# A change to a kernel

A Trainium2 kernel in Tile for eight cores. Each change is traced through the code before it is run; then its result is given, and at the end why.

## The inputs

From the reference program:

~~~python
kernel_name = 'mk_adj_resnorm_d4_adj_r2_a10181'
~~~

The reference program's inputs, by name, type and shape, before any split over the cores:

~~~text
x: bfloat16 [128, 128, 128]
adj: bfloat16 [128, 128]
L0_gnn_edge_bias: bfloat16 [128, 128]
L0_gnn_gate_weight: bfloat16 [128, 1]
L0_gnn_bias_gate: bfloat16 [128, 1]
L0_gnn_out_edge_bias: bfloat16 [128, 128]
L0_gnn_out_gate_weight: bfloat16 [128, 1]
L0_gnn_out_bias_gate: bfloat16 [128, 1]
L0_gnn_loop_gate: bfloat16 [128, 1]
L1_gnn_Wg0: bfloat16 [128, 128]
L1_gnn_bg0: bfloat16 [128]
L1_gnn_Wg1: bfloat16 [128, 128]
L1_gnn_bg1: bfloat16 [128]
L1_gnn_Wih: bfloat16 [4, 512, 128]
L1_gnn_Whh: bfloat16 [4, 512, 128]
L1_gnn_bih: bfloat16 [4, 512]
L1_gnn_bhh: bfloat16 [4, 512]
L2_gnn_W1: bfloat16 [256, 128]
L2_gnn_b1: bfloat16 [256]
L2_gnn_g1: bfloat16 [256]
L2_gnn_be1: bfloat16 [256]
L2_gnn_W2: bfloat16 [128, 256]
L2_gnn_b2: bfloat16 [128]
L2_gnn_g2: bfloat16 [128]
L2_gnn_be2: bfloat16 [128]
L3_gnn_W: bfloat16 [128, 384]
~~~

## The kernel

This version passes the check below.

~~~python
from concourse import mybir
from concourse.masks import make_identity
from concourse.libnrt import ArmIdentity, get_dma_mask_from_physical
F32 = mybir.dt.float32
BF = mybir.dt.bfloat16
FP = mybir.dt.float16
AF = mybir.ActivationFunctionType
OP = mybir.AluOpType
AX = mybir.AxisListType
NB = 4
NS = 4
EPS = 1e-5
NEG = -1e30
def input_shard_spec():
    return {"x": (("core_a", "core_b", "hbm"), None, None)}
def _root_of(arm):
    chip = int(arm) - int(arm) % 8
    want = arm.logical - arm.logical % 8
    cores = [chip + k for k in range(8)]
    root = [k for k in cores if ArmIdentity(k, n=128).logical == want][0]
    return root, cores
def kernel(tc, ins, outs):
    nc = tc.nc
    PE, V, S, G = nc.tensor, nc.vector, nc.scalar, nc.gpsimd
    groups = [list(range(8))]
    def mm(out, lhsT, rhs, start=True, stop=True):
        return PE.matmul(out, lhsT, rhs, start=start, stop=stop)
    with tc.sbuf_pool(name="const", bufs=1) as cp, tc.sbuf_pool(name="work", bufs=2) as wp:
        def C(shape, dt, name):
            return cp.tile(shape, dt, name=name)
        def bc_mid(ap, n):
            return ap.unsqueeze(1).broadcast_to((ap.shape[0], n, ap.shape[1]))
        def bc_in(ap, n):
            return ap.unsqueeze(2).broadcast_to((ap.shape[0], ap.shape[1], n))
        nhalf = C([128, 16], F32, "nhalf")
        V.memset(nhalf[:], -0.5)
        warm = C([128, 1], F32, "warm")
        S.activation(warm[:], nhalf[:, 0:1], AF.Sigmoid)
        ident = C([128, 128], BF, "ident")
        make_identity(nc, ident[:])
        adj = C([128, 128], BF, "adj")
        nc.sync.dma_start(out=adj[:], in_=ins["adj"][:, :])
        xs = [C([128, NB, 128], BF, f"x{s}") for s in range(NS)]
        def load_x(s):
            nc.sync.dma_start(out=xs[s][:], in_=ins["x"][s * NB:(s + 1) * NB].rearrange("b n d -> n b d"))
        gw = C([128, 3], BF, "gw")
        gb = C([128, 3], BF, "gb")
        eb = C([128, 2, 128], BF, "eb")
        wg = C([128, 2, 128], BF, "wg")
        bg = C([128, 2, 128], BF, "bg")
        rsum = C([128, 128], BF, "rsum")
        V.memset(rsum[:], 0.0)
        V.memset(gb[:], 0.0)
        V.memset(bg[:], 0.0)
        ones = C([128, 1], BF, "ones")
        V.memset(ones[:], 1.0)
        load_x(0)
        nc.scalar.dma_start(out=gw[:, 0:1], in_=ins["L0_gnn_gate_weight"][:, :])
        nc.scalar.dma_start(out=gw[:, 1:2], in_=ins["L0_gnn_out_gate_weight"][:, :])
        nc.scalar.dma_start(out=gw[:, 2:3], in_=ins["L0_gnn_loop_gate"][:, :])
        G.dma_start(out=gb[:, 0:1], in_=ins["L0_gnn_bias_gate"][:, :])
        G.dma_start(out=gb[:, 1:2], in_=ins["L0_gnn_out_bias_gate"][:, :])
        nc.sync.dma_start(out=eb[:, 0, :], in_=ins["L0_gnn_edge_bias"][:, :])
        nc.sync.dma_start(out=eb[:, 1, :], in_=ins["L0_gnn_out_edge_bias"][:, :])
        load_x(1)
        nc.sync.dma_start(out=wg[:, 0, :], in_=ins["L1_gnn_Wg0"][:, :])
        nc.sync.dma_start(out=wg[:, 1, :], in_=ins["L1_gnn_Wg1"][:, :])
        load_x(2)
        load_x(3)
        lb = C([32, 128], BF, "lb")
        G.dma_start(out=bg[0:1, 0, :], in_=ins["L1_gnn_bg0"].rearrange("(o h) -> o h", o=1))
        G.dma_start(out=bg[0:1, 1, :], in_=ins["L1_gnn_bg1"].rearrange("(o h) -> o h", o=1))
        G.dma_start(out=lb[0:16, :], in_=ins["L1_gnn_bih"].rearrange("p (g h) -> (p g) h", h=128))
        G.dma_start(out=lb[16:32, :], in_=ins["L1_gnn_bhh"].rearrange("p (g h) -> (p g) h", h=128))
        wih = C([128, 4, 4, 128], BF, "wih")
        whh = C([128, 4, 4, 128], BF, "whh")
        nc.sync.dma_start_transpose(out=wih[:].rearrange("d p g h -> d (p g h)"), in_=ins["L1_gnn_Wih"].rearrange("p g h -> (p g) h"))
        nc.sync.dma_start_transpose(out=whh[:].rearrange("d p g h -> d (p g h)"), in_=ins["L1_gnn_Whh"].rearrange("p g h -> (p g) h"))
        w1 = C([128, 2, 128], BF, "w1")
        nc.sync.dma_start_transpose(out=w1[:].rearrange("d a h -> d (a h)"), in_=ins["L2_gnn_W1"][:, :])
        w2n = C([128, 2, 128], BF, "w2n")
        nc.sync.dma_start(out=w2n[:].rearrange("o a h -> o (a h)"), in_=ins["L2_gnn_W2"][:, :])
        bnp = C([128, 6], BF, "bnp")
        for i, nm in enumerate(("L2_gnn_g1", "L2_gnn_be1")):
            for a in range(2):
                nc.sync.dma_start(out=bnp[:, 2 * i + a:2 * i + a + 1], in_=ins[nm][a * 128:(a + 1) * 128].rearrange("(h o) -> h o", o=1))
        nc.sync.dma_start(out=bnp[:, 4:5], in_=ins["L2_gnn_g2"].rearrange("(h o) -> h o", o=1))
        nc.sync.dma_start(out=bnp[:, 5:6], in_=ins["L2_gnn_be2"].rearrange("(h o) -> h o", o=1))
        wa = C([128, 384], BF, "wa")
        nc.sync.dma_start(out=wa[:], in_=ins["L3_gnn_W"][:, :])
        identh = C([128, 128], FP, "identh")
        ainT = C([128, 128], BF, "ainT")
        aoutT = C([128, 128], BF, "aoutT")
        adjT = C([128, 128], BF, "adjT")
        ahatT = C([128, 128], BF, "ahatT")
        mskN = C([128, 128], BF, "mskN")
        mskT = C([128, 128], BF, "mskT")
        w2 = C([128, 2, 128], BF, "w2")
        lbias = C([128, 16], F32, "lbias")
        x1s = [C([128, NB, 128], BF, f"x1_{s}") for s in range(NS)]
        x2s = [C([128, NB, 128], BF, f"x2_{s}") for s in range(NS)]
        x3s = [C([128, NB, 128], BF, f"x3_{s}") for s in range(NS)]
        aggs = [C([128, NB * 128], BF, f"agg_{s}") for s in range(NS)]
        h2s = [C([128, NB, 128], BF, f"h2_{s}") for s in range(NS)]
        st1 = C([128, 2, NS, 6], F32, "st1")
        st2 = C([128, NS, 6], F32, "st2")
        rcv1 = C([128, 8, 2 * NS * 6], F32, "rcv1")
        rcv2 = C([128, 8, NS * 6], F32, "rcv2")
        qbd = C([128, 16, 4, 128], BF, "qbd")
        vaug = C([128, 16, 4, 33], BF, "vaug")
        selg = C([128, 4, 128], BF, "selg")
        hm = C([128, 4], F32, "hm")
        blk = C([128, 4], F32, "blk")
        mpad = [C([128, 128], BF, f"mpad{i}") for i in range(2)]
        def rsqrt(dst, src, n):
            G.tensor_scalar(dst, src, EPS, None, OP.add)
            G.tensor_tensor(dst, dst, nhalf[:, 0:n], OP.pow)
        def layernorm(dst, src, na):
            st = wp.tile([128, NB, 6], F32, name="ln_st", bufs=3)
            mv = wp.tile([128, NB, 2], F32, name="ln_mv", bufs=3)
            rs = wp.tile([128, NB], F32, name="ln_rs", bufs=3)
            for b in range(NB):
                V.bn_stats(st[:, b, :], src[:, b, :])
            for b in range(NB):
                V.bn_aggr(mv[:, b, :], st[:, b, :])
            rsqrt(rs[:], mv[:, :, 1], NB)
            if na:
                nm = wp.tile([128, NB], F32, name="ln_nm", bufs=3)
                V.scalar_tensor_tensor(nm[:], mv[:, :, 0], -1.0, rs[:], OP.mult, OP.mult)
            for b in range(NB):
                if b < na:
                    S.activation(dst[:, b, :], src[:, b, :], AF.Identity, bias=nm[:, b:b + 1], scale=rs[:, b:b + 1])
                else:
                    V.tensor_scalar(dst[:, b, :], src[:, b, :], mv[:, b, 0:1], rs[:, b:b + 1], OP.subtract, OP.mult)
        with tc.block(schedule_with_timeline_sim=True), tc.psum_pool(name="pg", bufs=5) as pg, tc.psum_pool(name="pw", bufs=3) as pw:
            def W():
                return pw.tile([128, 512], F32, name="w")
            def GT():
                return pg.tile([128, 512], F32, name="g")
            p0 = W()
            mm(p0[:, 0:128], adj[:], ident[:])
            V.tensor_copy(adjT[:], p0[:, 0:128])
            t0 = wp.tile([128, 128], F32, name="t0")
            t1 = wp.tile([128, 128], F32, name="t1")
            V.tensor_scalar(t1[:], adj[:], 0.0, None, OP.is_gt)
            V.scalar_tensor_tensor(t1[:], adj[:], 0.0, t1[:], OP.min, OP.add)
            V.tensor_scalar(t0[:], adjT[:], 0.0, None, OP.min)
            V.tensor_tensor(t0[:], t0[:], t0[:], OP.mult)
            V.scalar_tensor_tensor(ainT[:], adjT[:], 0.0, t0[:], OP.max, OP.add)
            V.tensor_tensor(aoutT[:], t1[:], adjT[:], OP.mult)
            def l0(s, na):
                x = xs[s]
                pt = W()
                for b in range(NB):
                    mm(pt[:, b * 128:(b + 1) * 128], x[:, b, :], ident[:])
                xT = wp.tile([128, 512], BF, name="xT")
                S.activation(xT[:], pt[:], AF.Copy)
                pz = W()
                for b in range(NB):
                    mm(pz[:, b * 3:b * 3 + 3], xT[:, b * 128:(b + 1) * 128], gw[:])
                z = wp.tile([128, NB, 3], F32, name="z")
                V.tensor_tensor(z[:], pz[:, 0:12].rearrange("p (b k) -> p b k", k=3), bc_mid(gb[:], NB), OP.add)
                sg = wp.tile([128, 3, NB], F32, name="sg")
                S.activation(sg[:].rearrange("p k b -> p b k"), z[:], AF.Sigmoid)
                yield
                xf = x[:].rearrange("p b d -> p (b d)")
                ph = []
                for k, w in ((0, ainT), (1, aoutT)):
                    t = GT()
                    mm(t[:], w[:], xf, True, False)
                    mm(t[:], ident[:], bc_mid(eb[:, k, :], NB), False, True)
                    ph.append(t)
                yield
                ms = [wp.tile([128, NB, 128], BF, name=f"ms{k}") for k in range(3)]
                G.tensor_tensor(ms[2][:], x[:], bc_in(sg[:, 2, :], 128), OP.mult)
                V.tensor_tensor(ms[0][:], ph[0][:].rearrange("p (b d) -> p b d", d=128), bc_in(sg[:, 0, :], 128), OP.mult)
                if na:
                    for b in range(NB):
                        S.activation(ms[1][:, b, :], ph[1][:, b * 128:(b + 1) * 128], AF.Copy, scale=sg[:, 1, b:b + 1])
                else:
                    V.tensor_tensor(ms[1][:], ph[1][:].rearrange("p (b d) -> p b d", d=128), bc_in(sg[:, 1, :], 128), OP.mult)
                sm = wp.tile([128, NB, 128], BF, name="sm")
                V.tensor_tensor(sm[:], ms[0][:], ms[1][:], OP.add)
                V.tensor_tensor(sm[:], sm[:], ms[2][:], OP.add)
                rx = wp.tile([128, NB, 128], BF, name="rx")
                V.scalar_tensor_tensor(rx[:], sm[:], 0.0, x[:], OP.max, OP.add)
                yield
                layernorm(x1s[s], rx, na)
                yield
            def gcn(s):
                x1 = x1s[s]
                pa = W()
                for b in range(NB):
                    mm(pa[:, b * 128:(b + 1) * 128], x1[:, b, :], adjT[:])
                yT = wp.tile([128, 512], BF, name="yT")
                S.activation(yT[:], pa[:], AF.Copy)
                yield
                pb = W()
                mm(pb[:], rsum[:], bc_mid(bg[:, 0, :], NB), True, False)
                for b in range(NB):
                    mm(pb[:, b * 128:(b + 1) * 128], yT[:, b * 128:(b + 1) * 128], wg[:, 0, :], False, b == NB - 1)
                h1 = wp.tile([128, NB, 128], BF, name="h1")
                S.activation(h1[:].rearrange("p b d -> p (b d)"), pb[:], AF.Relu)
                yield
                pc = W()
                for b in range(NB):
                    mm(pc[:, b * 128:(b + 1) * 128], h1[:, b, :], adjT[:])
                y2 = wp.tile([128, 512], BF, name="yT")
                S.activation(y2[:], pc[:], AF.Copy)
                yield
                pd = W()
                mm(pd[:], bg[:, 1, :], bc_mid(rsum[:], NB), True, False)
                mm(pd[:], wg[:, 1, :], y2[:], False, True)
                V.tensor_scalar(h2s[s][:].rearrange("p b d -> p (b d)"), pd[:], 0.0, None, OP.max)
                yield
            def step(q, p, xin, hprev, cprev, hout, n, nw):
                first = hprev is None
                tg = wp.tile([128, 2, 512], FP, name=f"tc{q}", bufs=2) if cprev is None else cprev
                sg = wp.tile([128, 3, 512], FP, name=f"sgm{q}", bufs=2)
                ps = {}
                order = (2, 0, 3) if first else (2, 0, 1, 3)
                for gi in order:
                    ps[gi] = GT()
                    mm(ps[gi][:, 0:n], wih[:, p - 1, gi, :], xin, True, first)
                if not first:
                    for gi in order:
                        mm(ps[gi][:, 0:n], whh[:, p - 1, gi, :], hprev, False, True)
                for gi in order:
                    dst = tg[:, 0, 0:n] if gi == 2 else sg[:, min(gi, 2), 0:n]
                    k = (p - 1) * 4 + gi
                    S.activation(dst, ps[gi][:, 0:n], AF.Tanh if gi == 2 else AF.Sigmoid, bias=lbias[:, k:k + 1])
                nt = wp.tile([128, 2, 512], FP, name=f"tc{q}", bufs=2)
                c = nt[:, 1, 0:n]
                if first:
                    mk = V.tensor_tensor(c, sg[:, 0, 0:n], tg[:, 0, 0:n], OP.mult)
                    if not marks:
                        marks.append(mk)
                else:
                    pr = wp.tile([128, 2, 512], FP, name=f"pr{q}", bufs=1)
                    V.tensor_tensor(pr[:, :, 0:n], sg[:, 0:2, 0:n], tg[:, :, 0:n], OP.mult)
                    V.tensor_tensor(c, pr[:, 0, 0:n], pr[:, 1, 0:n], OP.add)
                th = wp.tile([128, 512], FP, name=f"th{q}", bufs=2)
                S.activation(th[:, 0:n], c, AF.Tanh)
                if hout is None:
                    h = wp.tile([128, 512], FP, name=f"hh{q}", bufs=2)
                    V.tensor_tensor(h[:, 0:n], sg[:, 2, 0:n], th[:, 0:n], OP.mult)
                    return h[:, 0:n], nt
                V.tensor_tensor(hout, sg[:, 2, 0:n].rearrange("p (b w) -> p b w", w=nw), th[:, 0:n].rearrange("p (b w) -> p b w", w=nw), OP.mult)
                return None, None
            def lstm(q, chunks, hb):
                nb = NB * len(chunks)
                for i, s in enumerate(chunks):
                    step(q, 1, h2s[s][:], None, None, hb[:, i * NB:(i + 1) * NB, :], NB * 128, 128)
                    yield
                for p in range(2, 5):
                    nw = 128 // p
                    h, c = None, None
                    for j in range(p):
                        xin = hb[:, :, j:nw * p:p]
                        last = hb[:, :, p - 1:nw * p:p] if j == p - 1 else None
                        h, c = step(q, p, xin, h, c, last, nb * nw, nw)
                        yield
            def tail(s, hb, na):
                pr = GT()
                mm(pr[:], ident[:], x1s[s][:].rearrange("p b d -> p (b d)"), True, False)
                for b in range(NB):
                    mm(pr[:, b * 128:(b + 1) * 128], hb[:, b, :], identh[:], False, b == NB - 1)
                layernorm(x2s[s], pr[:].rearrange("p (b d) -> p b d", d=128), na)
                yield
                pa = W()
                for b in range(NB):
                    mm(pa[:, b * 128:(b + 1) * 128], x2s[s][:, b, :], ahatT[:])
                if na:
                    S.activation(aggs[s][:], pa[:], AF.Copy)
                else:
                    V.tensor_copy(aggs[s][:], pa[:])
                yield
                for a in range(2):
                    ph = W()
                    mm(ph[:], w1[:, a, :], aggs[s][:])
                    V.bn_stats(st1[:, a, s, :], ph[:])
                yield
            def prep_mid():
                pr = W()
                mm(pr[0:1, 0:128], ones[:, 0:1], adjT[:])
                V.tensor_copy(rsum[0:1, :], pr[0:1, 0:128])
                sel = wp.tile([32, 16], BF, name="sel")
                V.tensor_tensor(sel[:], ident[0:32, 0:16], ident[0:32, 16:32], OP.add)
                pl = W()
                mm(pl[:, 0:16], lb[:], sel[:])
                V.tensor_copy(lbias[:], pl[:, 0:16])
                yield
            marks = []
            def prep_late():
                while not marks:
                    yield
                with tc.issue_after(marks[0].ins):
                    yield from prep_late2()
            def prep_late2():
                V.tensor_copy(identh[:], ident[:])
                an = wp.tile([128, 128], F32, name="an")
                anT = wp.tile([128, 128], F32, name="anT")
                V.tensor_tensor(an[:], adj[:], ident[:], OP.add)
                V.tensor_tensor(anT[:], adjT[:], ident[:], OP.add)
                dg = wp.tile([128, 4], F32, name="dg")
                V.reduce_sum(dg[:, 0:1], an[:], axis=AX.X)
                V.reduce_sum(dg[:, 1:2], anT[:], axis=AX.X)
                tmp = wp.tile([128, 128], F32, name="tmpd")
                V.tensor_tensor(tmp[:], an[:], ident[:], OP.mult)
                V.reduce_sum(dg[:, 2:3], tmp[:], axis=AX.X)
                V.tensor_tensor(dg[:, 0:1], dg[:, 0:1], dg[:, 1:2], OP.add)
                V.tensor_tensor(dg[:, 0:1], dg[:, 0:1], dg[:, 2:3], OP.subtract)
                G.tensor_tensor(dg[:, 3:4], dg[:, 0:1], nhalf[:, 0:1], OP.pow)
                dd = wp.tile([128, 128], F32, name="dd")
                V.tensor_scalar(dd[:], ident[:], dg[:, 3:4], None, OP.mult)
                pp = W()
                mm(pp[:, 0:128], an[:], dd[:])
                V.tensor_scalar(ahatT[:], pp[:, 0:128], dg[:, 3:4], None, OP.mult)
                yield
                V.tensor_scalar(mskN[:], adj[:], 0.0, NEG, OP.is_equal, OP.mult)
                V.tensor_scalar(mskT[:], adjT[:], 0.0, NEG, OP.is_equal, OP.mult)
                for a in range(2):
                    pq = W()
                    mm(pq[:, 0:128], w2n[:, a, :], ident[:])
                    V.tensor_copy(w2[:, a, :], pq[:, 0:128])
                yield
                V.reduce_sum(blk[:], ident[:, 0:16].rearrange("p (b h) -> p b h", h=4), axis=AX.X)
                V.reduce_sum(hm[:], ident[:, 0:16].rearrange("p (b h) -> p h b", h=4), axis=AX.X)
                V.tensor_scalar(selg[:], bc_in(blk[:], 128), -1.0, None, OP.mult)
                yield
                G.memset(vaug[:, :, :, 32:33], 1.0)
                for t in mpad:
                    G.memset(t[:], 0.0)
                for g in range(NS):
                    G.memset(qbd[:, g * NB:(g + 1) * NB].rearrange("p b h i -> p (b h i)").bitcast(F32), 0.0)
                    yield
            def weave(gens, lag):
                live, rnd, todo = [], 0, list(gens)
                while live or todo:
                    if todo and rnd % lag == 0:
                        live.append(todo.pop(0))
                    for g in list(live):
                        if next(g, 0) == 0:
                            live.remove(g)
                    rnd += 1
                    yield
            def chain(*gens):
                for g in gens:
                    yield from g
            STREAMS = [[0, 2], [1, 3]]
            def stream(q):
                chunks = STREAMS[q]
                na = 2
                yield from weave([chain(l0(s, na), gcn(s)) for s in chunks], 1)
                hb = C([128, NB * len(chunks), 128], FP, f"hb_{q}")
                yield from lstm(q, chunks, hb)
                if q == 0:
                    V.tensor_copy(rcv1[:, 0, 0:1], hb[:, 0, 0:1])
                nt = 2
                yield from weave([tail(s, hb[:, i * NB:(i + 1) * NB, :], nt) for i, s in enumerate(chunks)], 1)
            jobs = [(0, stream(0)), (0, stream(1)), (1, prep_mid()), (9, prep_late())]
            live, rnd = [], 0
            while live or jobs:
                while jobs and jobs[0][0] <= rnd:
                    live.append(jobs.pop(0)[1])
                for g in list(live):
                    if next(g, 0) == 0:
                        live.remove(g)
                rnd += 1
        def exchange(st, nch, name):
            rcv = rcv1 if nch == 2 else rcv2
            with tc.collective(replica_groups=groups, shared_outs=[rcv[:]], sems=1) as cc:
                (sem,) = cc.sems
                inc = cc.remote_dma_broadcast_einops(rcv[:], st, remote_sem=sem, repeat="R p f -> S p R f")
                cc.wait_inc(sem, inc, acquire=[rcv[:]])
            mv = C([128, nch, 2], F32, name + "_mv")
            for a in range(nch):
                V.bn_aggr(mv[:, a, :], rcv[:, :, a * NS * 6:(a + 1) * NS * 6].rearrange("p r (s k) -> p r s k", k=6))
            var = C([128, nch], F32, name + "_v")
            rsqrt(var[:], mv[:, :, 1], nch)
            return mv, var
        def affine(mv, var, gam, bet, nch, name):
            sc = C([128, nch], F32, name + "_sc")
            sh = C([128, nch], F32, name + "_sh")
            V.tensor_tensor(sc[:], var[:], gam, OP.mult)
            V.tensor_tensor(sh[:], mv[:, :, 0], sc[:], OP.mult)
            V.tensor_tensor(sh[:], bet, sh[:], OP.subtract)
            return sc, sh
        def ln_stats(src, nb, tag):
            st = wp.tile([128, nb, 6], F32, name=f"{tag}_st", bufs=3)
            mv = wp.tile([128, nb, 2], F32, name=f"{tag}_mv", bufs=3)
            rs = wp.tile([128, nb], F32, name=f"{tag}_rs", bufs=3)
            for b in range(nb):
                V.bn_stats(st[:, b, :], src[:, b, :])
            for b in range(nb):
                V.bn_aggr(mv[:, b, :], st[:, b, :])
            rsqrt(rs[:], mv[:, :, 1], nb)
            return mv, rs
        V.tensor_copy(rcv2[:, 0, 0:1], st1[:, 0, NS - 1, 0:1])
        mv1, var1 = exchange(st1[:].rearrange("p a s k -> p (a s k)"), 2, "ex1")
        sc1, sh1 = affine(mv1, var1, bnp[:, 0:2], bnp[:, 2:4], 2, "af1")
        with tc.psum_pool(name="po", bufs=1, reuse_waits="tile") as po, tc.psum_pool(name="pw2", bufs=4, reuse_waits="tile") as pw2:
            outp = [po.tile([128, 512], F32, name=f"outp{s}") for s in range(NS)]
            with tc.block(schedule_with_timeline_sim=True):
                for s in range(NS):
                    hT = wp.tile([128, 2, 512], BF, name="hT", bufs=3)
                    for a in range(2):
                        ph = pw2.tile([128, 512], F32, name="w2p")
                        mm(ph[:], w1[:, a, :], aggs[s][:])
                        if a == 1 and s in (0, 2):
                            V.tensor_scalar(hT[:, a, :], ph[:], sc1[:, a:a + 1], sh1[:, a:a + 1], OP.mult, OP.add)
                            V.tensor_scalar(hT[:, a, :], hT[:, a, :], 0.0, None, OP.max)
                        else:
                            S.activation(hT[:, a, :], ph[:], AF.Relu, bias=sh1[:, a:a + 1], scale=sc1[:, a:a + 1])
                    for a in range(2):
                        mm(outp[s][:], w2[:, a, :], hT[:, a, :], a == 0, a == 1)
                    V.bn_stats(st2[:, s, :], outp[s][:])
            mv2, var2 = exchange(st2[:].rearrange("p s k -> p (s k)"), 1, "ex2")
            sc2, sh2 = affine(mv2, var2, bnp[:, 4:5], bnp[:, 5:6], 1, "af2")
            for s in range(NS):
                yb = wp.tile([128, 512], BF, name="yb")
                nv = 256 if s == 0 else 0
                S.activation(yb[:, nv:512], outp[s][:, nv:512], AF.Identity, bias=sh2[:, 0:1], scale=sc2[:, 0:1])
                if nv:
                    V.tensor_scalar(yb[:, 0:nv], outp[s][:, 0:nv], sc2[:, 0:1], sh2[:, 0:1], OP.mult, OP.add)
                pr = pw2.tile([128, 512], F32, name="w2p")
                mm(pr[:], ident[:], x2s[s][:].rearrange("p b d -> p (b d)"), True, False)
                for b in range(NB):
                    mm(pr[:, b * 128:(b + 1) * 128], yb[:, b * 128:(b + 1) * 128], ident[:], False, b == NB - 1)
                src = pr[:].rearrange("p (b d) -> p b d", d=128)
                mv, rs = ln_stats(src, NB, "lx")
                nm = wp.tile([128, NB], F32, name="lx_nm", bufs=3)
                V.scalar_tensor_tensor(nm[:], mv[:, :, 0], -1.0, rs[:], OP.mult, OP.mult)
                for b in range(NB):
                    if b < 2:
                        S.activation(x3s[s][:, b, :], src[:, b, :], AF.Identity, bias=nm[:, b:b + 1], scale=rs[:, b:b + 1])
                    else:
                        V.tensor_scalar(x3s[s][:, b, :], src[:, b, :], mv[:, b, 0:1], rs[:, b:b + 1], OP.subtract, OP.mult)
        fin = C([128, 16 * 128], BF, "fin")
        out = outs[0]
        PIECES = [(0, 4), (4, 4), (8, 4), (12, 2), (14, 2)]
        gaths = [nc.dram_tensor(f"gath{i}", [8, nb, 128, 128], BF) for i, (b0, nb) in enumerate(PIECES)]
        moved = []
        def send_piece(cc, i, last=False):
            sends = [i] if i < len(PIECES) else []
            waits = [i - 1] if i > 0 else []
            if last:
                waits.append(i)
            for arm in tc.SwitchCoreId([mybir.EngineType.Pool, mybir.EngineType.SP], n=128):
                root, cores = _root_of(arm)
                if int(arm) == root:
                    if i == 0:
                        cc.wait_entry_barrier(synchronizes=[])
                    for w in waits:
                        b0, nb = PIECES[w]
                        inc = sum(get_dma_mask_from_physical(k, root).bit_count() for k in cores if k != root)
                        cc.wait_inc(cc.sems[w], inc, acquire=[gaths[w][:, :, :, :]])
                        mv = nc.sync.dma_start(
                            out=out[16:128].rearrange("(r b) n d -> r b (n d)", b=16)[:, b0:b0 + nb, :],
                            in_=gaths[w][1:8].rearrange("r b n d -> r b (n d)"),
                        )
                        for o in moved:
                            tc.declare_no_dep(mv.ins, o.ins, reason="disjoint rows of out")
                        moved.append(mv)
                else:
                    me = arm.logical % 8
                    for w in sends:
                        b0, nb = PIECES[w]
                        src = fin[:, b0 * 128:(b0 + nb) * 128].rearrange("p (b d) -> p b d", d=128)
                        dst = gaths[w][me].rearrange("b n d -> n b d")
                        cc.remote_dma(dst, src, remote_sem=cc.sems[w], pid=root % 8, routing_id=arm.pa.rid, dma_engine_mask=get_dma_mask_from_physical(int(arm), root))
            for w in sends:
                b0, nb = PIECES[w]
                nc.scalar.dma_start(out=out[b0:b0 + nb].rearrange("b n d -> n b d"), in_=fin[:, b0 * 128:(b0 + nb) * 128].rearrange("p (b d) -> p b d", d=128))
        with tc.collective(replica_groups=groups, shared_outs=[t[:, :, :, :] for t in gaths], sems=len(PIECES)) as cc:
            with tc.psum_pool(name="pa", bufs=2, reuse_waits="tile") as pa, tc.psum_pool(name="pss", bufs=2, reuse_waits="tile") as pss, tc.psum_pool(name="pt2", bufs=2, reuse_waits="tile") as pt2, tc.psum_pool(name="pv", bufs=2, reuse_waits="tile") as pvp:
                def qkv(g):
                    x3 = x3s[g]
                    pt = pa.tile([128, 512], F32, name="a")
                    for b in range(NB):
                        mm(pt[:, b * 128:(b + 1) * 128], x3[:, b, :], ident[:])
                    x3T = wp.tile([128, 512], BF, name="x3T")
                    S.activation(x3T[:], pt[:], AF.Copy)
                    pq = pa.tile([128, 512], F32, name="a")
                    mm(pq[:], wa[:, 0:128], x3T[:])
                    for h in range(4):
                        S.activation(qbd[32 * h:32 * h + 32, g * NB:(g + 1) * NB, h, :], pq[32 * h:32 * h + 32, :].rearrange("p (b i) -> p b i", i=128), AF.Copy, scale=float(1.0 / 32 ** 0.5))
                    pk = pa.tile([128, 512], F32, name="a")
                    mm(pk[:], wa[:, 128:256], x3T[:])
                    kT = wp.tile([128, 512], BF, name="kT")
                    S.activation(kT[:], pk[:], AF.Copy)
                    pv = pa.tile([128, 512], F32, name="a")
                    for b in range(NB):
                        mm(pv[:, b * 128:(b + 1) * 128], x3T[:, b * 128:(b + 1) * 128], wa[:, 256:384])
                    S.activation(vaug[:, g * NB:(g + 1) * NB, :, 0:32], pv[:].rearrange("p (b h d) -> p b h d", h=4, d=32), AF.Copy)
                    return kT
                def maxes(g, kT):
                    mp = mpad[g % 2]
                    for b in range(NB):
                        ps = pss.tile([128, 512], F32, name="s")
                        mm(ps[:], ident[:], bc_mid(mskN[:], 4), True, False)
                        for h in range(4):
                            mm(ps[:, h * 128:(h + 1) * 128], qbd[:, g * NB + b, h, :], kT[:, b * 128:(b + 1) * 128], False, h == 3)
                        V.tensor_reduce(mp[:, b * 4:b * 4 + 4], ps[:].rearrange("p (h j) -> p h j", h=4), axis=AX.X, op=OP.max)
                        yield
                    pm = pvp.tile([128, 512], F32, name="v")
                    mm(pm[:, 0:128], mp[:], ident[:])
                    mbd = wp.tile([128, 4, 128], BF, name="mbd")
                    V.tensor_tensor(mbd[:], bc_mid(pm[:, 0:128], 4), bc_in(hm[:], 128), OP.mult)
                    mbds[g] = mbd
                def attn(g, kT):
                    mbd = mbds[g]
                    for b2 in range(2):
                        po2 = None
                        for bb in range(2):
                            b = b2 * 2 + bb
                            pst = pt2.tile([128, 512], F32, name="st")
                            mm(pst[:], ident[:], bc_mid(mskT[:], 4), True, False)
                            mm(pst[:], kT[:, b * 128:(b + 1) * 128], qbd[:, g * NB + b, :, :].rearrange("p h i -> p (h i)"), False, False)
                            mm(pst[:], selg[:, b, :], mbd[:].rearrange("p h i -> p (h i)"), False, True)
                            P = wp.tile([128, 512], BF, name="P", bufs=4)
                            S.activation(P[:], pst[:], AF.Exp)
                            if po2 is None:
                                po2 = pvp.tile([128, 512], F32, name="v")
                                pov = po2[:, 0:264].rearrange("p (b h e) -> p b h e", b=2, h=4)
                            for h in range(4):
                                mm(pov[:, bb, h, :], P[:, h * 128:(h + 1) * 128], vaug[:, g * NB + b, h, :])
                            yield
                        rd = wp.tile([128, 8], F32, name="rd")
                        at = wp.tile([128, 2, 4, 32], BF, name="at", bufs=3)
                        V.reciprocal(rd[:].rearrange("p (b h) -> p b h", h=4), pov[:, :, :, 32])
                        V.tensor_tensor(at[:].rearrange("p b h e -> p (b h) e"), po2[:, 0:264].rearrange("p (c e) -> p c e", e=33)[:, :, 0:32], bc_in(rd[:], 32), OP.mult)
                        r4 = wp.tile([128, 2, 128], BF, name="r4", bufs=3)
                        V.tensor_tensor(r4[:], at[:].rearrange("p b h e -> p b (h e)"), x3s[g][:, b2 * 2:b2 * 2 + 2, :], OP.add)
                        mv, rs = ln_stats(r4, 2, "l3")
                        flush()
                        pend.append((g, b2, r4, mv, rs))
                def flush():
                    while pend:
                        g, b2, r4, mv, rs = pend.pop(0)
                        for b in range(2):
                            c = (g * NB + b2 * 2 + b) * 128
                            V.tensor_scalar(fin[:, c:c + 128], r4[:, b, :], mv[:, b, 0:1], rs[:, b:b + 1], OP.subtract, OP.mult)
                        if g == NS - 1:
                            send_piece(cc, NS - 1 + b2, b2 == 1)
                        elif b2 == 1:
                            send_piece(cc, g)
                pend = []
                mbds = {}
                kts = {}
                kts[0] = qkv(0)
                for _ in maxes(0, kts[0]):
                    pass
                for g in range(NS):
                    nxt = None
                    if g + 1 < NS:
                        kts[g + 1] = qkv(g + 1)
                        nxt = maxes(g + 1, kts[g + 1])
                    for _ in attn(g, kts[g]):
                        if nxt:
                            next(nxt, None)
                    if nxt:
                        for _ in nxt:
                            pass
                flush()
~~~

## The check

Each version is built for the chip and then run in the instruction-level simulator with its race detector on. The run must end, and the outputs must be finite and agree with the reference within bounds. A version can fail by a data race, a semaphore race, a deadlock, NaN or inf, wrong values, a read of memory that it has not written, or a refusal by the build. The simulator fills memory that was never written with NaN and refuses most reads of bytes that still belong to an earlier tile. Tile gives a tile its slot at its first write; tiles of one tag take their slots in the order in which the code first writes them, while other ready work may be reordered; a deadlock over slots is found when the kernel is built.

## Change 1, to the kernel above

~~~diff
--- before.py
+++ after.py
@@ -483,8 +483,8 @@
                     S.activation(x3T[:], pt[:], AF.Copy)
                     pq = pa.tile([128, 512], F32, name="a")
                     mm(pq[:], wa[:, 0:128], x3T[:])
-                    for h in range(4):
-                        S.activation(qbd[32 * h:32 * h + 32, g * NB:(g + 1) * NB, h, :], pq[32 * h:32 * h + 32, :].rearrange("p (b i) -> p b i", i=128), AF.Copy, scale=float(1.0 / 32 ** 0.5))
+                    qT = qts[g] = wp.tile([128, 512], BF, name="qT")
+                    S.activation(qT[:], pq[:], AF.Copy, scale=float(1.0 / 32 ** 0.5))
                     pk = pa.tile([128, 512], F32, name="a")
                     mm(pk[:], wa[:, 128:256], x3T[:])
                     kT = wp.tile([128, 512], BF, name="kT")
@@ -500,7 +500,7 @@
                         ps = pss.tile([128, 512], F32, name="s")
                         mm(ps[:], ident[:], bc_mid(mskN[:], 4), True, False)
                         for h in range(4):
-                            mm(ps[:, h * 128:(h + 1) * 128], qbd[:, g * NB + b, h, :], kT[:, b * 128:(b + 1) * 128], False, h == 3)
+                            mm(ps[:, h * 128:(h + 1) * 128], qts[g][32 * h:32 * h + 32, b * 128:(b + 1) * 128], kT[32 * h:32 * h + 32, b * 128:(b + 1) * 128], False, h == 3)
                         V.tensor_reduce(mp[:, b * 4:b * 4 + 4], ps[:].rearrange("p (h j) -> p h j", h=4), axis=AX.X, op=OP.max)
                         yield
                     pm = pvp.tile([128, 512], F32, name="v")
@@ -516,7 +516,8 @@
                             b = b2 * 2 + bb
                             pst = pt2.tile([128, 512], F32, name="st")
                             mm(pst[:], ident[:], bc_mid(mskT[:], 4), True, False)
-                            mm(pst[:], kT[:, b * 128:(b + 1) * 128], qbd[:, g * NB + b, :, :].rearrange("p h i -> p (h i)"), False, False)
+                            for h in range(4):
+                                mm(pst[:, h * 128:(h + 1) * 128], kT[32 * h:32 * h + 32, b * 128:(b + 1) * 128], qts[g][32 * h:32 * h + 32, b * 128:(b + 1) * 128], False, False)
                             mm(pst[:], selg[:, b, :], mbd[:].rearrange("p h i -> p (h i)"), False, True)
                             P = wp.tile([128, 512], BF, name="P", bufs=4)
                             S.activation(P[:], pst[:], AF.Exp)
@@ -546,6 +547,7 @@
                         elif b2 == 1:
                             send_piece(cc, g)
                 pend = []
+                qts = {}
                 mbds = {}
                 kts = {}
                 kts[0] = qkv(0)
~~~

### Trace

1. The diff, hunk by hunk.
   - `qkv`: four ScalarE copies of 32-partition slices into the block-diagonal `qbd` become one copy into a new `wp` tile `qT`, [128, 512] BF, `bufs=2`, also stored in `qts[g]`.
   - `maxes`: the four matmuls into `ps` change from K=128 (`qbd[:, g * NB + b, h, :]`, full `kT`) to K=32 slices `32 * h:32 * h + 32` of `qts[g]` and `kT`.
   - `attn`: one K=128, N=512 matmul into `pst` becomes four K=32, N=128 matmuls.
   - Setup: `qts = {}` is added beside `mbds`.

2. `qkv`: is `qT` legal and fully written? `S.activation(qT[:], pq[:], AF.Copy, scale=...)` reads one PSUM bank and writes 128×512 bf16 in SBUF, with the same scale as before. Partition 32h+d holds head h, and column b*128+i holds token i of batch b. Growth is 2 × 1 KiB per partition, and the full SBUF total is not formed here. `qts` is assigned before `qts[0] = ...` runs in `kts[0] = qkv(0)`. Every byte is written before a reader.

3. Can two slots of `qT` run out? `qkv(0)` takes slot 0 and `qkv(1)` slot 1. `attn(0)` and `maxes(1)` then read both. `qkv(2)` is traced after the `attn(0)` loop ends, and the last reader of `qts[0]` is batch 3 of `attn(0)`, already traced. For g=3 nothing more is allocated. `kT` has the same lifetime and the same two slots, so no cycle arises.

4. Are the values equal? In the old `maxes`, `qbd` column block h was nonzero only on partitions 32h..32h+31, so contracting over 128 rows gave q_h·k_h. The new K=32 slice contracts exactly those rows. Output shape is [128, 128] per head, in `ps[:, h*128:(h+1)*128]`. In `attn`, `kT` is stationary and the result is [j, i] at column h*128+i, matching the old (h i) order. Arithmetic agrees.

5. Do the accumulation flags hold? `mm(ps[:], ident[:], bc_mid(mskN[:], 4), True, False)` covers all 512 columns and four quadrants, so it clears and then sets every bit. The four heads follow with start False and add. In `pst` the closing `selg` matmul has start False and stop True. The flags are sound.

6. Where do the new matmuls sit in the array? Operands start at partition 32h, so the row tiles are 0, 32, 64 and 96. Those positions are permitted, and lhsT and rhs share the start. Output starts at partition 0 with M=128, so all column groups are used. For b=0, h=0 is row tile (0,0), writing columns 0..127; h=1 is row tile (32,0), writing columns 128..255; h=3 is row tile (96,0), writing 384..511. A [128, 512] F32 tile is 2048 bytes per partition, exactly one bank. All four writes therefore go to the same bank and the same four quadrants.

7. Does anything order those four writes? The code between them is only the `for h in range(4)` loop on one engine. TensorE queue order is the sole link. The Trainium skill's TensorE page states that matmuls on different row tiles run concurrently, starting about 4 ns apart. With N=128 each streams for at least 53 ns, so h=0 and h=1 overlap. The Trainium skill's PSUM page states that different row tiles may not access one bank at the same time, that software must synchronize them, and that such writes raise a collision at four or more fp32 columns. Disjoint columns do not separate them, since the conflict is per bank and quadrant. Tile's dependency tracking gives two TensorE instructions queue order only, which does not suffice across row tiles, so no semaphore is generated.

8. `attn` repeats the pattern: for b=0, 1, 2, 3 the four heads write the one bank of `pst` from four row tiles. It is reached after `maxes(0)`, where the first instance already occurs. Before the change every matmul here spanned 128 rows, so no pair used separate row tiles.

9. Is there a leftover hazard from `qbd`? It keeps its `G.memset` but has no reader. Removing the ScalarE writes drops no needed wait.

10. Ranking: slots, shapes, bits and values close. The first fault is the set of overlapping row-tile writes into the bank of `ps` in `maxes(0)`, batch 0, present on every schedule. The forecast is a PSUM bank conflict reported as a data race.

Verdict before the run: it fails with a data race (chance of passing: 12 in 100).

### Result

The version failed with a data race.

~~~text
concourse.bass_interp.WorkerRaceCondition: Worker process crashed during simulation: 1 (exit code 1), 2 (exit code 1), 3 (exit code 1), 4 (exit code 1), 5 (exit code 1), 6 (exit code 1), 7 (exit code 1), 8 (exit code 1)
Worker 1 raised bass_rust.PsumBankConflict: PSUM bank conflict (core 0): PE WRITE(s_1432) and the earlier PE WRITE(s_1432) both use PSUM bank 2, partitions 0-31, and nothing orders them: the earlier instruction is PE instruction #665 and engine PE is only synchronized with PE instructions through #655. PSUM collision: two Tensor Engine matmuls from different row tiles (stationary operands at SBUF partitions 0 and 32, tiling mode 32x128) write the same PSUM bank quadrant (partitions 0-127 and 0-127) without ordering. The PE array runs different row tiles of one tiling mode concurrently; on trn2 [cut]
Prior Instruction I-1434 :  PE Matmult wait:S[Activation_88]>=174 out=[dt.float32@s_1432_set:[[512, 128], [1, 128]]] in=[dt.bfloat16@kT_1424_set:[[512, 32], [1, 128]], dt.bfloat16@qT_1420_set:[[512, 32], [1, 128]]] start_tensor_calc=False stop_tensor_calc=False tile_size=(32, 128) tile_position=(0, 0) ldweights=False  layer=timed_kernel
Current Instruction I-1435 :  PE Matmult out=[dt.float32@s_1432_set+128:[[512, 128], [1, 128]]] in=[dt.bfloat16@kT_1424_set+16384:[[512, 32], [1, 128]], dt.bfloat16@qT_1420_set+16384:[[512, 32], [1, 128]]] start_tensor_calc=False stop_tensor_calc=False tile_size=(32, 128) tile_position=(32, 0) ldweights=False  layer=timed_kernel
Prior Instruction Traceback:
File "kernel.py", line 554, in kernel
for _ in maxes(0, kts[0]):
File "kernel.py", line 503, in maxes
mm(ps[:, h * 128:(h + 1) * 128], qts[g][32 * h:32 * h + 32, b * 128:(b + 1) * 128], kT[32 * h:32 * h + 32, b * 128:(b + 1) * 128], False, h == 3)
File "kernel.py", line 27, in mm
~~~

## Trying a fix

Step 7 found this fault. The message's s_1432 is `ps` of `maxes`, I-1434 is head 0 in row tile (0, 0), and I-1435 is head 1 at (32, 0), offset 128, bank 2. Step 8's `pst` repeats it. Each bank must hold one head across four batches.

~~~diff
--- before.py
+++ after.py
@@ -497,10 +497,10 @@
                 def maxes(g, kT):
                     mp = mpad[g % 2]
-                    for b in range(NB):
+                    for h in range(4):
                         ps = pss.tile([128, 512], F32, name="s")
                         mm(ps[:], ident[:], bc_mid(mskN[:], 4), True, False)
-                        for h in range(4):
-                            mm(ps[:, h * 128:(h + 1) * 128], qts[g][32 * h:32 * h + 32, b * 128:(b + 1) * 128], kT[32 * h:32 * h + 32, b * 128:(b + 1) * 128], False, h == 3)
-                        V.tensor_reduce(mp[:, b * 4:b * 4 + 4], ps[:].rearrange("p (h j) -> p h j", h=4), axis=AX.X, op=OP.max)
+                        for b in range(NB):
+                            mm(ps[:, b * 128:(b + 1) * 128], qts[g][32 * h:32 * h + 32, b * 128:(b + 1) * 128], kT[32 * h:32 * h + 32, b * 128:(b + 1) * 128], False, b == NB - 1)
+                        V.tensor_reduce(mp[:, h:16:4], ps[:].rearrange("p (b j) -> p b j", b=NB), axis=AX.X, op=OP.max)
                         yield
                     pm = pvp.tile([128, 512], F32, name="v")
@@ -511,21 +511,25 @@
                 def attn(g, kT):
                     mbd = mbds[g]
+                    Ps = []
+                    for h in range(4):
+                        pst = pt2.tile([128, 512], F32, name="st")
+                        mm(pst[:], ident[:], bc_mid(mskT[:], 4), True, False)
+                        for b in range(NB):
+                            mm(pst[:, b * 128:(b + 1) * 128], kT[32 * h:32 * h + 32, b * 128:(b + 1) * 128], qts[g][32 * h:32 * h + 32, b * 128:(b + 1) * 128], False, False)
+                        for b in range(NB):
+                            mm(pst[:, b * 128:(b + 1) * 128], selg[:, b, :], mbd[:, h, :], False, b == NB - 1)
+                        P = wp.tile([128, 512], BF, name="P", bufs=4)
+                        S.activation(P[:], pst[:], AF.Exp)
+                        Ps.append(P)
+                        yield
                     for b2 in range(2):
                         po2 = None
                         for bb in range(2):
                             b = b2 * 2 + bb
-                            pst = pt2.tile([128, 512], F32, name="st")
-                            mm(pst[:], ident[:], bc_mid(mskT[:], 4), True, False)
-                            for h in range(4):
-                                mm(pst[:, h * 128:(h + 1) * 128], kT[32 * h:32 * h + 32, b * 128:(b + 1) * 128], qts[g][32 * h:32 * h + 32, b * 128:(b + 1) * 128], False, False)
-                            mm(pst[:], selg[:, b, :], mbd[:].rearrange("p h i -> p (h i)"), False, True)
-                            P = wp.tile([128, 512], BF, name="P", bufs=4)
-                            S.activation(P[:], pst[:], AF.Exp)
                             if po2 is None:
                                 po2 = pvp.tile([128, 512], F32, name="v")
                                 pov = po2[:, 0:264].rearrange("p (b h e) -> p b h e", b=2, h=4)
                             for h in range(4):
-                                mm(pov[:, bb, h, :], P[:, h * 128:(h + 1) * 128], vaug[:, g * NB + b, h, :])
-                            yield
+                                mm(pov[:, bb, h, :], Ps[h][:, b * 128:(b + 1) * 128], vaug[:, g * NB + b, h, :])
                         rd = wp.tile([128, 8], F32, name="rd")
                         at = wp.tile([128, 2, 4, 32], BF, name="at", bufs=3)
~~~

Every `ps` and `pst` now receives K=32 writes from one row tile, and a bank passes to another head only after the reduce or Exp has read it. Four `P` tiles live together and exactly fill `bufs=4`; all eight PSUM banks stay allocated as before. The main risk is the 128-row mask and `selg` matmuls sharing a bank with row tile 32, 64 or 96, a pair the first message does not name. Chance of passing: 83 in 100.

The patched version passed the check.

The pass confirms that one head per bank removes the conflict in `maxes`, and that 128-row matmuls sharing a bank with one row tile are accepted; it was not run on a chip. The patch cures the fault and keeps `qT`. "Each bank must hold one head" is too strong: a semaphore between row tiles would also order them. Given up are the single `selg` matmul per bank and starting a batch's `pov` matmuls once that batch's own Exp is done: each Exp now covers one head of all four batches, so a batch needs all four.

## Why change 1 failed

The rule comes from the message and from the Trainium skill's PSUM page: different row tiles must not write one bank and quadrant at the same time, and software must order them. Before the change `qbd` and the full `kT` gave every matmul in these banks 128 rows, so no second row tile existed. A chip would be harmed: the page reports error 1004, measured at four or more fp32 columns per matmul.

The trace in hindsight. Step 7 decided it; step 6 supplied the geometry.

The result settles that queue order does not count as order between row tiles. The same pattern in `attn`, step 8's second instance, was not reached, since the run stopped in `maxes(0)`. The patched version has neither instance. It still has K=32 matmuls, and consecutive heads still use different row tiles, but in different banks; a bank passes to another head only after VectorE or ScalarE has read it.

To carry over. When a change slices matmul operands to fewer than 128 partitions, take the row tile from each start partition and check that matmuls of different row tiles of one tiling mode do not write the same PSUM bank and quadrant unless something beyond queue order orders them; disjoint columns do not help.
